# A change to a kernel

A Trainium2 kernel in Tile. Each change is traced through the code before it is run; then its result is given, and at the end why.

## The inputs

From the reference program:

~~~python
kernel_name = 'mk_seq_postln_d1_jaxref_r4_21fde0'
_drawn_inputs = setup_inputs
def setup_inputs(seed: int=0):
    np.random.seed(seed)
    _w = jnp.asarray
    def _L0_attn_setup():
        import jax, jax.numpy as jnp
        import numpy as np
        D_MODEL = 512
        NUM_HEADS = 16
        HEAD_DIM = D_MODEL // NUM_HEADS
        def _rotary(x, head_dim):
            T = x.shape[-2]
            pos = jnp.arange(T, dtype=jnp.float32)[:, None]
            dim = jnp.arange(head_dim // 2, dtype=jnp.float32)[None, :]
            angle = pos * (1.0 / jnp.power(10000.0, 2.0 * dim / head_dim))
            cos = jnp.cos(angle)
            sin = jnp.sin(angle)
            x1 = x[..., :head_dim // 2]
            x2 = x[..., head_dim // 2:]
            return jnp.concatenate([x1 * cos - x2 * sin, x2 * cos + x1 * sin], axis=-1)
        key = jax.random.key(seed)
        ks = jax.random.split(key, 9)
        B, T, D, H, HD = (2, 512, D_MODEL, NUM_HEADS, HEAD_DIM)
        s = 1.0 / np.sqrt(D)
        return {'x': jax.random.normal(ks[0], (B, T, D), jnp.float32), 'Wq': jax.random.normal(ks[1], (D, D), jnp.float32) * s, 'bq': jnp.zeros((D,), jnp.float32), 'Wk': jax.random.normal(ks[2], (D, HD), jnp.float32) * s, 'bk': jnp.zeros((HD,), jnp.float32), 'Wv': jax.random.normal(ks[3], (D, HD), jnp.float32) * s, 'bv': jnp.zeros((HD,), jnp.float32), 'Wo': jax.random.normal(ks[4], (D, D), jnp.float32) * s, 'bo': jnp.zeros((D,), jnp.float32)}
    _L0_attn_in = _L0_attn_setup()
    def _L0_ffn_setup():
        import jax, jax.numpy as jnp
        import numpy as np
        EPS = 1e-08
        def _quantize(w):
            gamma = jnp.mean(jnp.abs(w))
            return jnp.clip(jnp.round(w / (gamma + EPS)), -1.0, 1.0)
        def _bitlinear(x, w):
            return jnp.matmul(x, _quantize(w).T)
        key = jax.random.key(seed)
        k1, k2, k3, k4 = jax.random.split(key, 4)
        d, h = (512, 1408)
        x = jax.random.normal(k1, (4, 512, d), dtype=jnp.float32)
        w1 = jax.random.normal(k2, (h, d), dtype=jnp.float32)
        w2 = jax.random.normal(k3, (h, d), dtype=jnp.float32)
        w3 = jax.random.normal(k4, (d, h), dtype=jnp.float32)
        return {'x': x, 'w1': w1, 'w2': w2, 'w3': w3}
    _L0_ffn_in = _L0_ffn_setup()
    _d = {'L0_attn_x': _L0_attn_in['x'], 'L0_attn_Wq': _L0_attn_in['Wq'], 'L0_attn_bq': _L0_attn_in['bq'], 'L0_attn_Wk': _L0_attn_in['Wk'], 'L0_attn_bk': _L0_attn_in['bk'], 'L0_attn_Wv': _L0_attn_in['Wv'], 'L0_attn_bv': _L0_attn_in['bv'], 'L0_attn_Wo': _L0_attn_in['Wo'], 'L0_attn_bo': _L0_attn_in['bo'], 'L0_ffn_w1': _L0_ffn_in['w1'], 'L0_ffn_w2': _L0_ffn_in['w2'], 'L0_ffn_w3': _L0_ffn_in['w3']}
    _x0 = _d['L0_attn_x']
    _d['L0_attn_x'] = jax.random.normal(jax.random.fold_in(jax.random.key(seed), 1), (4, 512, 512), dtype=_x0.dtype)
    del _x0
    return _d
def setup_inputs(seed=0):
    import zlib
    import numpy as np
    out = dict(_drawn_inputs(seed))
    spreads = {'L0_attn_bq': (0.0, 0.553),
     'L0_attn_bk': (0.0, 0.764),
     'L0_attn_bv': (0.0, 0.1),
     'L0_attn_bo': (0.0, 0.1)}
    factors = {}
    for name, (base, spread) in spreads.items():
        noise = np.random.default_rng([zlib.crc32(name.encode()), seed]).standard_normal(out[name].shape)
        drawn = base * np.exp(spread * noise) if base else spread * noise
        out[name] = jnp.asarray(drawn.astype(out[name].dtype))
    for name, factor in factors.items():
        out[name] = (out[name] * factor).astype(out[name].dtype)
    return out
~~~

## The kernel

This version passes the check below.

~~~python
from contextlib import ExitStack
import concourse.bass as bass
import concourse.tile as tile
from concourse import mybir
from concourse.bass import ts
from concourse.masks import make_identity
from concourse._compat import with_exitstack
F32 = mybir.dt.float32
F32R = mybir.dt.float32r
BF16 = mybir.dt.bfloat16
I32 = mybir.dt.int32
AF = mybir.ActivationFunctionType
ALU = mybir.AluOpType
AX = mybir.AxisListType
PSUM = bass.MemoryType.PSUM
DRAM = bass.MemoryType.DRAM
P = 128
HD = 32
HALF = HD // 2
LN_EPS = 1e-5
Q_EPS = 1e-8
@with_exitstack
def postln_block(
    ctx: ExitStack,
    tc: tile.TileContext,
    x: bass.AP,
    xT: bass.AP,
    wq: bass.AP,
    bq: bass.AP,
    wkv: bass.AP,
    bkv: bass.AP,
    wo: bass.AP,
    bo: bass.AP,
    wf: bass.AP,
    cos: bass.AP,
    sin: bass.AP,
    out: bass.AP,
):
    nc = tc.nc
    B, T, D = x.shape
    NC = D // P
    NT = T // P
    NF = wf.shape[1]
    NG = P // HD
    SCALE = 1.0 / float(HD) ** 0.5
    W = 512
    WARM = 24
    const = ctx.enter_context(tc.tile_pool(name="const", bufs=1))
    small = ctx.enter_context(tc.tile_pool(name="small", bufs=2))
    work = ctx.enter_context(tc.tile_pool(name="work", bufs=2))
    xp = ctx.enter_context(tc.tile_pool(name="xp", bufs=8))
    hp = ctx.enter_context(tc.tile_pool(name="hp", bufs=8))
    wp = ctx.enter_context(tc.tile_pool(name="wp", bufs=4))
    esp = ctx.enter_context(tc.tile_pool(name="esp", bufs=6))
    dram = ctx.enter_context(tc.tile_pool(name="dram", bufs=1, space=DRAM))
    ps_sc = ctx.enter_context(tc.tile_pool(name="ps_sc", bufs=2, space=PSUM))
    ps_acc = ctx.enter_context(tc.tile_pool(name="ps_acc", bufs=1, space=PSUM))
    ps_mm = ctx.enter_context(tc.tile_pool(name="ps_mm", bufs=2, space=PSUM))
    pin = tc.keep_in_program_order
    def mm(out, lhsT, rhs, start, stop):
        tc.keep_in_program_order(nc.tensor.matmul(out, lhsT=lhsT, rhs=rhs, start=start, stop=stop))
    def move(out, in_):
        pin(nc.sync.dma_start(out=out, in_=in_))
    def transpose(out, in_, identity):
        tc.keep_in_program_order(nc.tensor.transpose(out, in_, identity))
    ident = const.tile([P, P], F32, name="ident")
    make_identity(nc, ident)
    ones = const.tile([P, P], F32, name="ones")
    nc.gpsimd.memset(ones, 1.0)
    ones_r = const.tile([P, P], F32R, name="ones_r")
    nc.gpsimd.memset(ones_r.bitcast(F32), 1.0)
    one_i = const.tile([P, NT], I32, name="one_i")
    nc.gpsimd.memset(one_i, 1)
    wkv_sb = const.tile([P, NC, P], F32, name="wkv_sb")
    wq_sb = const.tile([P, NC, NC, P], F32, name="wq_sb")
    wo_sb = const.tile([P, NC, D], F32, name="wo_sb")
    bq_sb = const.tile([P, NC], F32, name="bq_sb")
    bkv_sb = const.tile([P, 1], F32, name="bkv_sb")
    bo_sb = const.tile([P, D], F32, name="bo_sb")
    cos_sb = const.tile([P, T], F32, name="cos_sb")
    sin_sb = const.tile([P, T], F32, name="sin_sb")
    class Batch:
        def __init__(self):
            self.transposed = -1
            self.negm, self.mx, self.ctxT, self.qT, self.xT = {}, {}, {}, [], []
    batches = [Batch() for _ in range(B)]
    chunks = iter([(b, c) for b in range(B) for c in range(NC)])
    def load_xT(n):
        for _ in range(n):
            b, c = next(chunks, (None, None))
            if b is not None:
                batches[b].xT.append(work.tile([P, T], F32, tag="xT", name="xT", bufs=6))
                move(batches[b].xT[c], xT[b, :, c, :])
    move(wkv_sb, wkv)
    load_xT(NC)
    move(wq_sb[:, 0], wq[:, 0])
    move(bkv_sb, bkv)
    move(bq_sb, bq)
    move(cos_sb, cos)
    move(sin_sb, sin)
    for c in range(1, NC):
        move(wq_sb[:, c], wq[:, c])
    load_xT(2)
    warm = ps_mm.tile([P, P], F32, tag="mm", name="warm")
    for _ in range(WARM):
        mm(warm, ones, ones, True, True)
    kept = [[dram.tile([P, W], F32R, name=f"w{m}_{f}") for f in range(NF)] for m in range(3)]
    def quantized():
        order = ((0, False), (1, False), (0, True), (2, False), (1, True), (2, True))
        jobs = [(m, last, f) for m, last in order for f in range(NF)]
        raws, part, hi = {}, {}, {}
        def load(k):
            if k < len(jobs):
                m, _, f = jobs[k]
                raws[k] = wp.tile([P, W], F32, tag="wd", name="raw", bufs=5)
                nc.gpsimd.dma_start(out=raws[k], in_=wf[m, f])
        AHEAD = 3
        for k in range(AHEAD):
            load(k)
        for k, (m, last, f) in enumerate(jobs):
            load(k + AHEAD)
            raw = raws.pop(k)
            if not last:
                if f == 0:
                    part[m] = small.tile([P, NF], F32, tag="part", name="part", bufs=3)
                junk = work.tile([P, W], BF16, tag="th", name="junk")
                pin(nc.scalar.activation(junk, raw, AF.Abs, accum_out=part[m][:, f : f + 1]))
            else:
                if f == 0:
                    row = small.tile([P, 1], F32, tag="row", name="row")
                    nc.vector.tensor_reduce(row, part[m], AX.X, ALU.add)
                    pg = ps_mm.tile([P, 1], F32, tag="mm", name="pg")
                    mm(pg, ones, row, True, True)
                    gamma = small.tile([P, 1], F32, tag="gamma", name="gamma")
                    nc.vector.tensor_scalar(gamma, pg, 1.0 / (NF * W * P), Q_EPS, ALU.mult, ALU.add)
                    hi[m] = small.tile([P, 1], F32, tag="hi", name="hi")
                    nc.vector.tensor_scalar(hi[m], gamma, 0.5, None, ALU.mult)
                sgn = work.tile([P, W], BF16, tag="th", name="sgn")
                pin(nc.scalar.activation(sgn, raw, AF.Sign, bias=hi[m]))
                q = wp.tile([P, W], F32R, tag="wg", name="q")
                pin(nc.vector.scalar_tensor_tensor(q, raw, hi[m], sgn, ALU.is_gt, ALU.min))
                nc.gpsimd.dma_start(out=kept[m][f].bitcast(F32), in_=q.bitcast(F32))
            yield
    swap = [(i + HALF) % HD for i in range(HD)]
    def rotated(outs, src, bias, r, n, pool):
        w = work.tile([P, T], F32, tag="rot_b", name="w")
        a = work.tile([P, T], F32, tag="rot_c", name="a", bufs=1)
        if pool:
            nc.gpsimd.tensor_tensor(a[0:n], r[0:n], cos_sb[0:n], ALU.mult)
        else:
            nc.vector.scalar_tensor_tensor(a[0:n], src[0:n], bias[0:n], cos_sb[0:n], ALU.add, ALU.mult)
        nc.vector.stream_shuffle(w[0:n], r[0:n], swap)
        nc.vector.tensor_tensor(w[0:n], w[0:n], sin_sb[0:n], ALU.mult)
        for out, rows in outs:
            nc.vector.tensor_tensor(out, a[rows], w[rows], ALU.add)
    def project_in(b):
        s = batches[b]
        n = P - HD
        pk = ps_mm.tile([P, T], F32, tag="mm", name="pk")
        for c in range(NC):
            mm(pk, wkv_sb[:, c, :], s.xT[c], c == 0, c == NC - 1)
            if c == 1:
                yield -1.8
        kv = work.tile([P, T], F32, tag="rot_a", name="kv")
        nc.scalar.activation(kv, pk, AF.Identity, bias=bkv_sb)
        s.kT = work.tile([P, T], F32, tag="kT", name="kT", bufs=3)
        rotated(
            [(s.kT[0:n], slice(0, n)), (s.kT[n:P], slice(0, HD))], pk, bkv_sb, kv, n, b == 0
        )
        yield 1.8
        s.qT = []
        for c in range(NC):
            while 2 * NC + 2 <= b * NC + c and now - NT * (b * NC + c - 2 * NC - 2) < NT:
                yield 0
            pq = ps_mm.tile([P, T], F32, tag="mm", name="pq")
            for d in range(NC):
                mm(pq, wq_sb[:, c, d, :], s.xT[d], d == 0, d == NC - 1)
                if d == 1:
                    yield -1.8
            r = work.tile([P, T], F32, tag="rot_a", name="r")
            nc.scalar.activation(r, pq, AF.Identity, bias=bq_sb[:, c : c + 1])
            s.qT.append(work.tile([P, T], F32, tag="qT", name="qT", bufs=10))
            rotated(
                [(s.qT[c], slice(0, P))], pq, bq_sb[:, c : c + 1], r, P, b == 0
            )
            if c == 0:
                pv = ps_mm.tile([P, NT, HD], F32, tag="mm", name="pv")
                for t in range(NT):
                    transpose(pv[:, t, :], kv[n:P, ts(t, P)], ident[n:P, n:P])
                s.v = work.tile([P, NT, HD], F32, tag="v", name="v", bufs=3)
                nc.scalar.copy(s.v, pv)
            yield 1.8
        load_xT(NC)
    def maxima(b, c, t):
        s = batches[b]
        if t == 0:
            s.mx[c] = small.tile([P, NG, NT], F32, tag="mx", name="mx")
        for j in range(2):
            ps = ps_sc.tile([P, 2, T], F32, tag="sc", name="ps")
            for i in range(2):
                rows = ts(2 * j + i, HD)
                mm(ps[:, i, :], s.qT[c][rows, ts(t, P)], s.kT[rows, :], True, True)
            with tc.high_priority():
                nc.vector.tensor_reduce(s.mx[c][:, 2 * j : 2 * j + 2, t], ps, AX.X, ALU.max)
    def spread(b, c):
        s = batches[b]
        pm = ps_mm.tile([NG * NT, P], F32, tag="mm", name="pm")
        transpose(pm, s.mx[c].rearrange("p i t -> p (i t)"), ident)
        m = small.tile([NG * NT, 2, P], F32R, tag="m", name="m")
        mH, mL = m[:, 0, :], m[:, 1, :]
        nc.scalar.mul(mH, pm, -1.0)
        nc.vector.scalar_tensor_tensor(mL, pm, -1.0, mH.bitcast(F32), ALU.mult, ALU.subtract)
        s.negm[c] = work.tile([P, T], F32R, tag="negm", name="negm", bufs=3)
        yield
        rows = dram.tile([2, NG, T], F32, tag="rows", name="rows", bufs=3)
        move(rows.rearrange("n i (t k) -> (i t) n k", k=P), m.bitcast(F32))
        yield
        for n in range(2):
            move(s.negm[c].bitcast(F32).rearrange("(i r) k -> i r k", r=HD)[:, n], rows[n])
        yield
    def scores(b, c, t):
        s = batches[b]
        pss = []
        for j in range(2):
            ps = ps_sc.tile([P, 2, T], F32, tag="sc", name="ps")
            pss.append(ps)
            for i in range(2):
                rows = ts(2 * j + i, HD)
                mm(ps[:, i, :], s.kT[rows, ts(t, P)], s.qT[c][rows, :], True, False)
        for j, ps in enumerate(pss):
            for i in range(2):
                rows = slice(HD * (2 * j + i), HD * (2 * j + i) + 2)
                mm(ps[:, i, :], ones_r[rows, :], s.negm[c][rows, :], False, True)
        es = []
        for j, ps in enumerate(pss):
            e = esp.tile([P, 2, T], F32, tag="es", name="es")
            with tc.high_priority():
                nc.scalar.activation(e, ps, AF.Exp, scale=SCALE)
            es.append(e)
        if b > 0:
            if t == 0:
                s.first = es
            elif t == 1:
                s.total = [work.tile([P, 2, T], F32, tag=f"total{j}", name="total", bufs=1) for j in range(2)]
                for j in range(2):
                    nc.gpsimd.tensor_tensor(s.total[j], s.first[j], es[j], ALU.add)
            else:
                for j in range(2):
                    nc.gpsimd.tensor_tensor(s.total[j], s.total[j], es[j], ALU.add)
        return es
    def columns(out, left, right, start, stop):
        for i in range(NG):
            mm(out[ts(i, HD), :], left, right[i // 2][:, i % 2, :], start, stop)
    def weigh(b, c, t, es):
        s = batches[b]
        if t == 0:
            s.acc = ps_acc.tile([P, T], F32, tag="acc", name="acc")
            s.ctxT[c] = work.tile([P, T], F32, tag="ctxT", name="ctxT", bufs=6)
        columns(s.acc, s.v[:, t, :], es, t == 0, t == NT - 1)
        if b == 0:
            if t == 0:
                s.den = ps_acc.tile([P, T], F32, tag="den", name="den")
            columns(s.den, ones[:, 0:HD], es, t == 0, t == NT - 1)
        if t == NT - 1:
            nc.scalar.copy(s.ctxT[c], s.acc)
    def normalize(b, c):
        s = batches[b]
        if b > 0:
            s.den = ps_acc.tile([P, T], F32, tag="den", name="den")
            columns(s.den, ones[:, 0:HD], s.total, True, True)
        sums = work.tile([P, T], F32, tag="sums", name="sums", bufs=1)
        nc.scalar.copy(sums, s.den)
        yield
        flat = [dram.tile([NG, T], F32, tag=f"flat{i}", name="flat", bufs=3) for i in range(2)]
        move(flat[0], sums.rearrange("(i r) k -> i r k", r=HD)[:, 0])
        yield
        few = small.tile([P, NG * T // P], F32, tag="few", name="few")
        move(few, flat[0].rearrange("i (r j) -> (i r) j", r=HD))
        yield
        pin(nc.vector.reciprocal(few, few))
        move(flat[1].rearrange("i (r j) -> (i r) j", r=HD), few)
        yield
        rden = work.tile([P, T], F32, tag="rden", name="rden", bufs=1)
        for i in range(NG):
            move(rden[ts(i, HD), :], flat[1][i].partition_broadcast(HD))
        yield
        pin(nc.gpsimd.tensor_tensor(s.ctxT[c], s.ctxT[c], rden, ALU.mult))
        yield
    def layernorm(hs, mv):
        n = len(hs)
        v, y, a, shift = (
            small.tile([P, NT], F32, tag=f"ln{k}", name="ln")[:, 0:n] for k in range(4)
        )
        half = small.tile([P, NT], I32, tag="half", name="half")[:, 0:n]
        nc.vector.tensor_scalar(v, mv[:, :, 1], LN_EPS, None, ALU.add)
        nc.vector.tensor_tensor(half, v.bitcast(I32), one_i[:, 0:n], ALU.logical_shift_right)
        nc.vector.tensor_scalar(y.bitcast(I32), half, -1.0, float(0x5F3759DF), ALU.mult, ALU.add)
        for _ in range(3):
            nc.vector.tensor_tensor(a, y, y, ALU.mult)
            nc.vector.scalar_tensor_tensor(a, a, -0.5, v, ALU.mult, ALU.mult)
            nc.vector.scalar_tensor_tensor(y, a, 1.5, y, ALU.add, ALU.mult)
        nc.vector.scalar_tensor_tensor(shift, mv[:, :, 0], -1.0, y, ALU.mult, ALU.mult)
        for t, h in enumerate(hs):
            nc.scalar.activation(h, h, AF.Identity, bias=shift[:, t : t + 1], scale=y[:, t : t + 1])
    def stats(h, mv, t):
        st = small.tile([P, 6], F32, tag="st", name="st", bufs=4)
        nc.vector.bn_stats(st, h)
        nc.vector.bn_aggr(mv[:, t, :], st)
    def load_x(b):
        batches[b].x = []
        for t in range(NT):
            xt = xp.tile([P, D], F32, tag="x", name="xt")
            move(xt, x[b, ts(t, P), :])
            nc.gpsimd.tensor_tensor(xt, xt, bo_sb, ALU.add)
            batches[b].x.append(xt)
        yield
    def split(head, tail, whole):
        nc.scalar.copy(head, whole)
        nc.vector.tensor_tensor(tail, whole, head.bitcast(F32), ALU.subtract)
    def load_weight(m, f):
        tag, bufs = ("wd", 5) if m == 2 else ("wg", 4)
        w = wp.tile([P, W], F32R, tag=tag, name=tag, bufs=bufs)
        move(w.bitcast(F32), kept[m][f].bitcast(F32))
        return w
    def project_out(b):
        s = batches[b]
        s.transposed = 0
        mv = small.tile([P, NT, 2], F32, tag="mv", name="mv")
        for t in range(NT):
            po = ps_mm.tile([P, D], F32, tag="mm", name="po")
            for c in range(NC):
                mm(po, s.ctxT[c][:, ts(t, P)], wo_sb[:, c, :], c == 0, c == NC - 1)
                if c == 1:
                    yield -1.8
            nc.vector.tensor_tensor(s.x[t], s.x[t], po, ALU.add)
            stats(s.x[t], mv, t)
            if t == NT - 1:
                layernorm(s.x, mv)
                ready = slot + 3
            yield 1.8
        while slot < ready or (b and not batches[b - 1].y_done):
            yield 0
        s.y = [work.tile([P, NC, T], F32R, tag=f"y{i}", name=f"y{i}", bufs=1) for i in range(2)]
        s.y_done = False
        for t in range(NT):
            pt = ps_mm.tile([P, NC, P], F32, tag="mm", name="pt")
            for c in range(NC):
                transpose(pt[:, c, :], s.x[t][:, ts(c, P)], ident)
            split(s.y[0][:, :, ts(t, P)], s.y[1][:, :, ts(t, P)], pt)
            s.transposed = t + 1
            yield 0.9
        s.w = [load_weight(m, 0) for m in range(2)] + [load_weight(0, 1)]
        fill.add(feed_forward(b))
    def feed_forward(b):
        s = batches[b]
        mv = small.tile([P, NT, 2], F32, tag="mv2", name="mv2")
        after = [(m, f) for f in range(NF) for m in range(2)][3:]
        parts = [range(f, min(f + 4, NF)) for f in range(0, NF, 4)]
        w3 = [[] for _ in parts]
        th = {}
        def product(k, m):
            w = s.w.pop(0).rearrange("p (c m) -> p c m", c=NC)
            if after:
                s.w.append(load_weight(*after.pop(0)))
            if len(w3[k]) < len(parts[k]):
                w3[k].append(load_weight(2, parts[k][len(w3[k])]))
            g = ps_mm.tile([P, T], F32, tag="mm", name="gu")
            for c in range(NC):
                for i, part in enumerate(s.y):
                    mm(g, w[:, c, :], part[:, c, :], c == 0 and i == 0, c == NC - 1 and i == 1)
            return g
        def gate(k, f):
            th[f] = work.tile([P, T], F32, tag="th", name="th")
            nc.scalar.activation(th[f], product(k, 0), AF.Tanh, scale=0.5)
        for k, fs in enumerate(parts):
            h = []
            for f in fs:
                if f not in th:
                    gate(k, f)
                    yield 1.9
                up = product(k, 1)
                hw = work.tile([P, T], F32, tag="hw", name="hw")
                nc.vector.scalar_tensor_tensor(hw, th[f], 1.0, up, ALU.add, ALU.mult)
                h.append([hp.tile([P, T], F32R, tag="h", name=f"h{i}") for i in range(2)])
                split(*h[-1], hw)
                s.y_done = f == NF - 1
                yield 1.9
            if fs[-1] + 1 < NF:
                gate(k + 1, fs[-1] + 1)
                yield 1.9
            for t in range(NT):
                while fs[-1] + 1 == NF and b + 1 < B and 0 <= batches[b + 1].transposed <= t:
                    yield 0
                po = ps_mm.tile([P, D], F32, tag="mm", name="po")
                for n, w in enumerate(w3[k]):
                    for i in range(2):
                        mm(
                            po,
                            h[n][i][:, ts(t, P)],
                            w,
                            n == 0 and i == 0,
                            n == len(fs) - 1 and i == 1,
                        )
                nc.vector.scalar_tensor_tensor(s.x[t], po, 0.5, s.x[t], ALU.mult, ALU.add)
                if fs[-1] + 1 == NF:
                    stats(s.x[t], mv, t)
                    if b + 1 == B:
                        layernorm(s.x[t : t + 1], mv[:, t : t + 1, :])
                        late.append((slot + 1, store(b, t)))
                    elif t == NT - 1:
                        layernorm(s.x, mv)
                yield 0.24 * 2 * len(fs)
        if b + 1 < B:
            for t in range(NT):
                late.append((slot + 2, store(b, t)))
    def store(b, t):
        move(out[b, ts(t, P), :], batches[b].x[t])
        yield
    class Fill:
        def __init__(self):
            self.gens, self.urgent, self.due, self.turn, self.open = [], [], 0.0, True, None
        def add(self, gen):
            self.gens.append(gen)
        def next_of(self, gens):
            while gens:
                length = next(gens[0], None)
                if length is not None:
                    self.open = gens if length < 0 else None
                    return abs(length)
                gens.pop(0)
            return None
        def one(self):
            if self.open is not None:
                return self.next_of(self.open)
            kinds = (self.urgent, self.gens) if self.turn else (self.gens, self.urgent)
            for gens in kinds:
                length = self.next_of(gens)
                if length:
                    self.turn = gens is self.gens
                    return length
            return 0
        def draw(self, us):
            self.due += us
            least = us > 0
            while least or self.due > 0.9:
                least = False
                length = self.one()
                if not length:
                    self.due = 0.0
                    break
                self.due -= length
    fill = Fill()
    weights = quantized()
    def quantize(n):
        for _ in range(n):
            next(weights, None)
    steps = [(b, c, t) for b in range(B) for c in range(NC) for t in range(NT)]
    LEAD = 6
    PER = NC * NT
    late = []
    slot = 0
    now = -1
    def next_slot(us):
        nonlocal slot
        slot += 1
        fill.draw(us)
        for entry in list(late):
            if slot >= entry[0] and next(entry[1], "end") == "end":
                late.remove(entry)
    def find_maxima(n):
        if n >= len(steps):
            return
        b, c, t = steps[n]
        while len(batches[b].qT) <= c:
            fill.one()
        maxima(b, c, t)
        if t == NT - 1:
            late.append((slot + (1 if now < 0 else 2), spread(b, c)))
    def feed(b):
        fill.urgent.append(project_out(b))
        yield
    fill.add(project_in(0))
    while not batches[0].qT:
        fill.one()
    for b in range(1, B):
        fill.add(project_in(b))
    for n in range(LEAD):
        find_maxima(n)
        quantize(2)
        next_slot(3.0)
        if n == 0:
            move(wo_sb, wo.rearrange("(c p) m -> p c m", p=P))
            move(bo_sb, bo.partition_broadcast(P))
    last = None
    for n, (b, c, t) in enumerate(steps):
        now = n
        pace = (1.8, 4.0, 4.8, 4.6)[b]
        es = scores(b, c, t)
        if last is not None:
            weigh(*last)
        last = (b, c, t, es)
        if t == NT - 1:
            begin = slot + (4 if b else 3)
            late.append((begin, normalize(b, c)))
            if c == NC - 1:
                late.append((begin + 6, feed(b)))
                late.append((slot + 4, load_x(b)))
        next_slot(0.4 * pace if b else 0)
        find_maxima(n + LEAD)
        quantize(4)
        next_slot(0.6 * pace if b else pace)
    weigh(*last)
    while late:
        next_slot(3.0)
    while fill.gens or fill.urgent or late:
        next_slot(4.0)
def kernel(
    L0_attn_x, L0_attn_Wq, L0_attn_bq, L0_attn_Wk, L0_attn_bk, L0_attn_Wv, L0_attn_bv,
    L0_attn_Wo, L0_attn_bo, L0_ffn_w1, L0_ffn_w2, L0_ffn_w3,
):
    import numpy as np
    import concourse.bacc as bacc
    from concourse.bass_utils import run_bass_kernel_spmd
    f32 = np.float32
    B, T, D = L0_attn_x.shape
    F = L0_ffn_w1.shape[0]
    NC, NF = D // P, F // P
    pos = np.arange(T, dtype=f32)[:, None]
    dim = np.arange(HALF, dtype=f32)[None, :]
    angle = pos * (f32(1.0) / np.power(f32(10000.0), f32(2.0) * dim / f32(HD)))
    c, s = np.cos(angle).T, np.sin(angle).T
    cos = np.tile(np.concatenate([c, c]), (P // HD, 1))
    sin = np.tile(np.concatenate([-s, s]), (P // HD, 1))
    def tiles(w):
        return np.asarray(w).reshape(NF, P, NC, P).transpose(0, 3, 2, 1).reshape(NF, P, D)
    wk, wv = np.asarray(L0_attn_Wk), np.asarray(L0_attn_Wv)
    bk, bv = np.asarray(L0_attn_bk), np.asarray(L0_attn_bv)
    ins = {
        "x": L0_attn_x,
        "xT": np.asarray(L0_attn_x).reshape(B, T, NC, P).transpose(0, 3, 2, 1),
        "wq": np.asarray(L0_attn_Wq).reshape(NC, P, NC, P).transpose(1, 2, 0, 3),
        "bq": np.asarray(L0_attn_bq).reshape(-1, P).T,
        "wkv": np.concatenate([wk, wk, wk, wv], axis=1).reshape(NC, P, P).transpose(1, 0, 2),
        "bkv": np.concatenate([bk, bk, bk, bv])[:, None],
        "wo": L0_attn_Wo,
        "bo": L0_attn_bo,
        "wf": np.stack(
            [tiles(L0_ffn_w1), tiles(L0_ffn_w2), np.asarray(L0_ffn_w3).T.reshape(NF, P, D)]
        ),
        "cos": cos,
        "sin": sin,
    }
    nc = bacc.Bacc("TRN2", target_bir_lowering=False, num_devices=1)
    arrays, args = {}, []
    for name, a in ins.items():
        a = np.ascontiguousarray(a)
        arrays[f"in_{name}"] = a
        args.append(
            nc.dram_tensor(f"in_{name}", a.shape, mybir.dt.from_np(a.dtype), kind="ExternalInput").ap()
        )
    args.append(nc.dram_tensor("out_0", L0_attn_x.shape, F32, kind="ExternalOutput").ap())
    with tile.TileContext(nc) as tc:
        postln_block(tc, *args)
    r = run_bass_kernel_spmd(nc, [arrays], core_ids=[0])
    return r.results[0]["out_0"]
~~~

## The check

Each version is built for the chip and then run in the instruction-level simulator with its race detector on. The run must end, and the outputs must be finite and agree with the reference within bounds. A version can fail by a data race, a semaphore race, a deadlock, NaN or inf, wrong values, a read of memory that it has not written, or a refusal by the build. The simulator fills memory that was never written with NaN and refuses most reads of bytes that still belong to an earlier tile. Tile gives a tile its slot at its first write; tiles of one tag take their slots in the order in which the code first writes them, while other ready work may be reordered; a deadlock over slots is found when the kernel is built. The race detector takes semaphore waits and drains, with what follows from them, as order. Queue order serves between TensorE's matmuls and transposes, except in the row-tile case below; on another engine it does not order a compute instruction's write after an earlier compute instruction's read, whatever the distance. It also counts as data races, when nothing orders them, two engines on one PSUM bank and 32-partition quadrant, reads included; two matmuls from different row tiles of one tiling mode into one bank and quadrant; and two Pool instructions in which different Q7 cores both read or both write the same 16 partitions, the cores being counted from each operand's start partition. A wait on an engine's compute instruction covers its earlier compute instructions. Most reads of SBUF or PSUM bytes last written under another tensor's name are refused, padding included.

## Change 1, to the kernel above

~~~diff
--- before.py
+++ after.py
@@ -71,18 +71,20 @@
     nc.gpsimd.memset(ones_r.bitcast(F32), 1.0)
     one_i = const.tile([P, NT], I32, name="one_i")
     nc.gpsimd.memset(one_i, 1)
-    wkv_sb = const.tile([P, NC, P], F32, name="wkv_sb")
-    wq_sb = const.tile([P, NC, NC, P], F32, name="wq_sb")
+    wkv_sb = hp.tile([P, NC, P], F32, tag="h", name="wkv_sb")
+    wq_sb = [hp.tile([P, NC, P], F32, tag="h", name="wq_sb") for _ in range(NC)]
+    cos_sb = hp.tile([P, T], F32, tag="h", name="cos_sb")
+    sin_sb = hp.tile([P, T], F32, tag="h", name="sin_sb")
     wo_sb = const.tile([P, NC, D], F32, name="wo_sb")
     bq_sb = const.tile([P, NC], F32, name="bq_sb")
     bkv_sb = const.tile([P, 1], F32, name="bkv_sb")
     bo_sb = const.tile([P, D], F32, name="bo_sb")
-    cos_sb = const.tile([P, T], F32, name="cos_sb")
-    sin_sb = const.tile([P, T], F32, name="sin_sb")
     class Batch:
         def __init__(self):
             self.transposed = -1
-            self.negm, self.mx, self.ctxT, self.qT, self.xT = {}, {}, {}, [], []
+            self.negm, self.mx, self.ctxT, self.xT = {}, {}, {}, []
+            self.qd, self.q = {}, {}
+            self.done = 0
     batches = [Batch() for _ in range(B)]
     chunks = iter([(b, c) for b in range(B) for c in range(NC)])
     def load_xT(n):
@@ -93,13 +95,13 @@
                 move(batches[b].xT[c], xT[b, :, c, :])
     move(wkv_sb, wkv)
     load_xT(NC)
-    move(wq_sb[:, 0], wq[:, 0])
+    move(wq_sb[0], wq[:, 0])
     move(bkv_sb, bkv)
     move(bq_sb, bq)
     move(cos_sb, cos)
     move(sin_sb, sin)
     for c in range(1, NC):
-        move(wq_sb[:, c], wq[:, c])
+        move(wq_sb[c], wq[:, c])
     load_xT(2)
     warm = ps_mm.tile([P, P], F32, tag="mm", name="warm")
     for _ in range(WARM):
@@ -142,6 +144,9 @@
                 nc.gpsimd.dma_start(out=kept[m][f].bitcast(F32), in_=q.bitcast(F32))
             yield
     swap = [(i + HALF) % HD for i in range(HD)]
+    def halves(head, tail, whole):
+        nc.scalar.copy(head, whole)
+        nc.gpsimd.tensor_tensor(tail, whole, head.bitcast(F32), ALU.subtract)
     def rotated(outs, src, bias, r, n, pool):
         w = work.tile([P, T], F32, tag="rot_b", name="w")
         a = work.tile([P, T], F32, tag="rot_c", name="a", bufs=1)
@@ -159,49 +164,67 @@
         pk = ps_mm.tile([P, T], F32, tag="mm", name="pk")
         for c in range(NC):
             mm(pk, wkv_sb[:, c, :], s.xT[c], c == 0, c == NC - 1)
-            if c == 1:
-                yield -1.8
         kv = work.tile([P, T], F32, tag="rot_a", name="kv")
         nc.scalar.activation(kv, pk, AF.Identity, bias=bkv_sb)
         s.kT = work.tile([P, T], F32, tag="kT", name="kT", bufs=3)
         rotated(
             [(s.kT[0:n], slice(0, n)), (s.kT[n:P], slice(0, HD))], pk, bkv_sb, kv, n, b == 0
         )
-        yield 1.8
-        s.qT = []
+        s.kr = work.tile([P, T], F32R, tag="kr", name="kr", bufs=3)
+        nc.scalar.copy(s.kr, s.kT)
+        low = slice(P // 2, P)
+        nc.gpsimd.tensor_tensor(s.kr[low], s.kT[low], s.kr[low].bitcast(F32), ALU.subtract)
+        yield 3.6
         for c in range(NC):
-            while 2 * NC + 2 <= b * NC + c and now - NT * (b * NC + c - 2 * NC - 2) < NT:
-                yield 0
             pq = ps_mm.tile([P, T], F32, tag="mm", name="pq")
             for d in range(NC):
-                mm(pq, wq_sb[:, c, d, :], s.xT[d], d == 0, d == NC - 1)
-                if d == 1:
-                    yield -1.8
+                mm(pq, wq_sb[c][:, d, :], s.xT[d], d == 0, d == NC - 1)
             r = work.tile([P, T], F32, tag="rot_a", name="r")
             nc.scalar.activation(r, pq, AF.Identity, bias=bq_sb[:, c : c + 1])
-            s.qT.append(work.tile([P, T], F32, tag="qT", name="qT", bufs=10))
-            rotated(
-                [(s.qT[c], slice(0, P))], pq, bq_sb[:, c : c + 1], r, P, b == 0
-            )
+            q = work.tile([P, T], F32, tag="q", name="q")
+            rotated([(q, slice(0, P))], pq, bq_sb[:, c : c + 1], r, P, b == 0)
+            q2 = work.tile([P, 2, T], F32R, tag="q2", name="q2")
+            halves(q2[:, 0, :], q2[:, 1, :], q)
+            s.done = c + 1
+            late.append((slot + 3, store_q(b, c, q, q2)))
             if c == 0:
                 pv = ps_mm.tile([P, NT, HD], F32, tag="mm", name="pv")
                 for t in range(NT):
                     transpose(pv[:, t, :], kv[n:P, ts(t, P)], ident[n:P, n:P])
                 s.v = work.tile([P, NT, HD], F32, tag="v", name="v", bufs=3)
                 nc.scalar.copy(s.v, pv)
-            yield 1.8
+            yield 3.6
         load_xT(NC)
-    def maxima(b, c, t):
-        s = batches[b]
-        if t == 0:
+    def store_q(b, c, q, q2):
+        whole = dram.tile([P, T], F32, tag="qw", name="qw", bufs=B * NC)
+        parts = dram.tile([NG, 2, HD, T], F32R, tag="qp", name="qp", bufs=B * NC)
+        move(whole, q)
+        for i in range(NG):
+            move(
+                parts[i].rearrange("n r t -> r n t").bitcast(F32), q2[ts(i, HD)].bitcast(F32)
+            )
+        batches[b].qd[c] = (whole, parts)
+        yield
+    def load_q(b, c):
+        q = batches[b].q[c] = work.tile([P, T], F32, tag="qT", name="qT", bufs=3)
+        move(q, batches[b].qd[c][0])
+    def load_head(b, c, i):
+        q = work.tile([P, T], F32R, tag="qr", name="qr", bufs=5)
+        for n in range(2):
+            move(
+                q[ts(n, P // 2)].bitcast(F32),
+                batches[b].qd[c][1][i].rearrange("n r t -> (n r) t").bitcast(F32),
+            )
+        return q
+    def maximum(b, c, i, t, q, own):
+        s = batches[b]
+        if i == 0 and t == 0:
             s.mx[c] = small.tile([P, NG, NT], F32, tag="mx", name="mx")
-        for j in range(2):
-            ps = ps_sc.tile([P, 2, T], F32, tag="sc", name="ps")
-            for i in range(2):
-                rows = ts(2 * j + i, HD)
-                mm(ps[:, i, :], s.qT[c][rows, ts(t, P)], s.kT[rows, :], True, True)
-            with tc.high_priority():
-                nc.vector.tensor_reduce(s.mx[c][:, 2 * j : 2 * j + 2, t], ps, AX.X, ALU.max)
+        pool, tag = (ps_acc, "den") if own else (ps_mm, "mm")
+        ps = pool.tile([P, T], F32, tag=tag, name="pmax")
+        mm(ps, q[:, ts(t, P)], s.kr, True, True)
+        with tc.high_priority():
+            nc.vector.tensor_reduce(s.mx[c][:, i, t : t + 1], ps, AX.X, ALU.max)
     def spread(b, c):
         s = batches[b]
         pm = ps_mm.tile([NG * NT, P], F32, tag="mm", name="pm")
@@ -226,7 +249,7 @@
             pss.append(ps)
             for i in range(2):
                 rows = ts(2 * j + i, HD)
-                mm(ps[:, i, :], s.kT[rows, ts(t, P)], s.qT[c][rows, :], True, False)
+                mm(ps[:, i, :], s.kT[rows, ts(t, P)], s.q[c][rows, :], True, False)
         for j, ps in enumerate(pss):
             for i in range(2):
                 rows = slice(HD * (2 * j + i), HD * (2 * j + i) + 2)
@@ -257,12 +280,13 @@
             s.acc = ps_acc.tile([P, T], F32, tag="acc", name="acc")
             s.ctxT[c] = work.tile([P, T], F32, tag="ctxT", name="ctxT", bufs=6)
         columns(s.acc, s.v[:, t, :], es, t == 0, t == NT - 1)
-        if b == 0:
-            if t == 0:
-                s.den = ps_acc.tile([P, T], F32, tag="den", name="den")
-            columns(s.den, ones[:, 0:HD], es, t == 0, t == NT - 1)
         if t == NT - 1:
             nc.scalar.copy(s.ctxT[c], s.acc)
+    def count(b, c, t, es):
+        s = batches[b]
+        if t == 0:
+            s.den = ps_acc.tile([P, T], F32, tag="den", name="den")
+        columns(s.den, ones[:, 0:HD], es, t == 0, t == NT - 1)
     def normalize(b, c):
         s = batches[b]
         if b > 0:
@@ -330,14 +354,12 @@
             po = ps_mm.tile([P, D], F32, tag="mm", name="po")
             for c in range(NC):
                 mm(po, s.ctxT[c][:, ts(t, P)], wo_sb[:, c, :], c == 0, c == NC - 1)
-                if c == 1:
-                    yield -1.8
             nc.vector.tensor_tensor(s.x[t], s.x[t], po, ALU.add)
             stats(s.x[t], mv, t)
             if t == NT - 1:
                 layernorm(s.x, mv)
                 ready = slot + 3
-            yield 1.8
+            yield 3.6
         while slot < ready or (b and not batches[b - 1].y_done):
             yield 0
         s.y = [work.tile([P, NC, T], F32R, tag=f"y{i}", name=f"y{i}", bufs=1) for i in range(2)]
@@ -418,20 +440,17 @@
         yield
     class Fill:
         def __init__(self):
-            self.gens, self.urgent, self.due, self.turn, self.open = [], [], 0.0, True, None
+            self.gens, self.urgent, self.due, self.turn = [], [], 0.0, True
         def add(self, gen):
             self.gens.append(gen)
         def next_of(self, gens):
             while gens:
                 length = next(gens[0], None)
                 if length is not None:
-                    self.open = gens if length < 0 else None
-                    return abs(length)
+                    return length
                 gens.pop(0)
             return None
         def one(self):
-            if self.open is not None:
-                return self.next_of(self.open)
             kinds = (self.urgent, self.gens) if self.turn else (self.gens, self.urgent)
             for gens in kinds:
                 length = self.next_of(gens)
@@ -441,9 +460,7 @@
             return 0
         def draw(self, us):
             self.due += us
-            least = us > 0
-            while least or self.due > 0.9:
-                least = False
+            while self.due > 0.9:
                 length = self.one()
                 if not length:
                     self.due = 0.0
@@ -456,48 +473,71 @@
             next(weights, None)
     steps = [(b, c, t) for b in range(B) for c in range(NC) for t in range(NT)]
     LEAD = 6
-    PER = NC * NT
     late = []
     slot = 0
     now = -1
-    def next_slot(us):
+    heads = {}
+    HEADS = 3
+    def due():
         nonlocal slot
         slot += 1
-        fill.draw(us)
         for entry in list(late):
             if slot >= entry[0] and next(entry[1], "end") == "end":
                 late.remove(entry)
-    def find_maxima(n):
-        if n >= len(steps):
+    def ask(k):
+        for n in range(len(heads), min(k + 1, len(steps))):
+            b, c, i = steps[n]
+            if c not in batches[b].qd:
+                break
+            heads[n] = load_head(b, c, i)
+    def find_maxima(k, t, own=False):
+        if k >= len(steps):
             return
-        b, c, t = steps[n]
-        while len(batches[b].qT) <= c:
-            fill.one()
-        maxima(b, c, t)
-        if t == NT - 1:
+        b, c, i = steps[k]
+        if t == 0:
+            ask(k + HEADS)
+            while k not in heads:
+                if batches[b].done <= c:
+                    fill.one()
+                due()
+                ask(k)
+        maximum(b, c, i, t, heads[k], own)
+        if i == NG - 1 and t == NT - 1:
             late.append((slot + (1 if now < 0 else 2), spread(b, c)))
     def feed(b):
         fill.urgent.append(project_out(b))
         yield
     fill.add(project_in(0))
-    while not batches[0].qT:
-        fill.one()
     for b in range(1, B):
         fill.add(project_in(b))
+    for _ in range(3):
+        fill.one()
+        due()
     for n in range(LEAD):
-        find_maxima(n)
-        quantize(2)
-        next_slot(3.0)
+        for t in range(NT):
+            find_maxima(n, t)
+            if t % 2:
+                fill.draw(2.0)
+                due()
         if n == 0:
             move(wo_sb, wo.rearrange("(c p) m -> p c m", p=P))
             move(bo_sb, bo.partition_broadcast(P))
+        if n == 2:
+            load_q(0, 0)
+        quantize(1)
     last = None
     for n, (b, c, t) in enumerate(steps):
         now = n
-        pace = (1.8, 4.0, 4.8, 4.6)[b]
+        part = (2.2, 4.0, 4.8, 4.6)[b] / 3
+        if t == 1 and n + NT <= len(steps) - 1:
+            load_q(*steps[n + NT - 1][:2])
+        find_maxima(n + LEAD, 0, b > 0)
         es = scores(b, c, t)
         if last is not None:
             weigh(*last)
+        find_maxima(n + LEAD, 1)
+        if last is not None and last[0] == 0:
+            count(*last)
         last = (b, c, t, es)
         if t == NT - 1:
             begin = slot + (4 if b else 3)
@@ -505,15 +545,18 @@
             if c == NC - 1:
                 late.append((begin + 6, feed(b)))
                 late.append((slot + 4, load_x(b)))
-        next_slot(0.4 * pace if b else 0)
-        find_maxima(n + LEAD)
-        quantize(4)
-        next_slot(0.6 * pace if b else pace)
+        fill.draw(part)
+        due()
+        find_maxima(n + LEAD, 2, b > 0)
+        quantize(3)
+        fill.draw(part)
+        find_maxima(n + LEAD, 3)
+        fill.draw(part)
+        due()
     weigh(*last)
-    while late:
-        next_slot(3.0)
     while fill.gens or fill.urgent or late:
-        next_slot(4.0)
+        fill.draw(3.0)
+        due()
 def kernel(
     L0_attn_x, L0_attn_Wq, L0_attn_bq, L0_attn_Wk, L0_attn_bk, L0_attn_Wv, L0_attn_bv,
     L0_attn_Wo, L0_attn_bo, L0_ffn_w1, L0_ffn_w2, L0_ffn_w3,
~~~

### Trace

1. The diff, hunk by hunk, with B=4, NC=NT=NG=4, NF=11.
 - `wkv_sb`, four `wq_sb` tiles, `cos_sb` and `sin_sb` move from `const` to `hp`, tag "h", 8 slots of 2 KiB. `Batch` gains `qd`, `q`, `done` and loses `qT`.
 - The `wq` loads are re-indexed.
 - New helper `halves`: a Scalar copy, then a Pool subtract.
 - `project_in`: mid-product yields go, `kr` (3 slots), `q` (2) and `q2` (2) arrive, and the loop `while 2 * NC + 2 <= b * NC + c and now - ...` is removed.
 - New `store_q`, `load_q` (tag qT, 3), `load_head` (tag qr, 5) and `maximum`, which takes one bank from "mm" or "den".
 - `scores` reads `s.q[c]`. `count` is split out of `weigh`.
 - `project_out` and `Fill` lose the half units.
 - `next_slot` becomes `due` plus explicit `fill.draw`. The lead-in and main loop are rewritten with new paces.

2. Weights in tag "h". Seven setup tiles are written, leaving one of 8 slots. The first `h` tiles of `feed_forward(0)` need the setup tiles released, so every `project_in` must be traced earlier. `fill.gens` holds projections 0 to 3 and `next_of` works only on `gens[0]`. `feed_forward(0)` is appended behind them by `fill.add(feed_forward(b))`. All readers of `wkv_sb`, `wq_sb`, `cos_sb` and `sin_sb` therefore precede it.

3. Space, per partition. Removed: 2+8+2+2 KiB from `const`, and qT falls from 20 to 6 KiB. Added: kr 6, q 4, q2 8, qr 10 KiB. That is 28 off and 28 on, so the sum does not grow. PSUM is still ps_sc 4 banks, ps_acc 2, ps_mm 2, which is 8.

4. Values of the new maximum. `parts[i]` is [2, 32, T] and is loaded twice, so `qr` rows are head, tail, head, tail of one head. `kr` rows 0-63 hold two copies of the rounded k. Rows 64-127 hold two copies of the remainder, from the subtract over `low`. The 128-row product is (head+tail)·k_head + (head+tail)·k_tail, the score of that head. Each `mx[c][:, i, t]` is written before `spread`, which is queued at i=3, t=3.

5. Are heads loaded before use? The three opening `fill.one()` calls give pk, pq0 and pq1, with `slot` going 0, 1, 2 to 3. `store_q(0,0)` is due at slot 1+3=4. `find_maxima(0, 0)` finds no head, calls `due()` (slot 4), the store sets `qd`, and `ask(0)` loads it. At most four heads (k to k+3) are live in 5 slots. For `load_q`, chunk 0 is loaded in the lead-in, then chunks 1, 2, 3 at n=1, 5, 9. Three slots serve, since chunk 0 is last read at n=3.

6. The removed guard: what else did it hold back? `kT`, `v` and `kr` have 3 slots each for 4 batches. `project_in(3)` needs the slot of `kT(0)`, last read by `scores(0,3,3)` at n=15, and of `v(0)`, last read by `weigh(0,3,3)`, traced at n=16. The question is at which n units of `project_in(3)` are traced. Each `project_in` is five units of 3.6: k, q0, q1, q2, q3. Units 1-5 belong to batch 0, 6-10 to batch 1, 11-15 to batch 2, and 16 is the k unit of batch 3.

7. Lead-in count. Three units come first. Then there are 12 draws of 2.0, a unit being taken while `self.due > 0.9`. `due` after each draw: -1.6 (unit), 0.4, -1.2 (unit), 0.8, -0.8 (unit), -2.4 (unit), -0.4, -2.0 (unit), 0, -1.6 (unit), 0.4, -1.2 (unit). That is seven units, ten in all, so the units of batches 0 and 1 are complete.

8. Main loop. `part` is 2.2/3 = 0.733, three draws per step. From -1.2, unit 11 comes at draw 3 (due 1.0, then -2.6). From -2.6, five draws give 1.067, so unit 12 is at draw 8. The later ones also take five draws each: unit 13 at 13, 14 at 18, 15 at 23, 16 at 28, 17 at 33. For unit 16, -2.333 + 5·0.733 = 1.33 passes 0.9 while four draws give 0.6. For unit 17, -2.267 + 3.667 = 1.4 passes while four give 0.67. Draw 28 is the first of n=9 and draw 33 the last of n=10. `done` is already 4 for batches 0 and 1, so no forced `fill.one()` moves this later, and one could only make it earlier.

9. Unit 16, n=9. pk(3) is computed, `kv` takes a rot_a slot, and `a` takes the only rot_c slot (`bufs=1`), releasing pk. The writes into `s.kT` for batch 3 need a fourth kT slot. Slots hold kT(0), kT(1), kT(2), and kT(0) is read by matmuls traced up to n=15. The write waits, and `a` stays held because that write reads it.

10. Unit 17, end of n=10. pq takes one of two "mm" banks. Since `b == 0` is false, `rotated` starts with `scalar_tensor_tensor(a[0:n], src[0:n], ...)`, which reads pq and needs the rot_c slot still held. pq stays. Then `c == 0`: the four transposes into `pv` take the other bank. Its only reader is `nc.scalar.copy(s.v, pv)`, whose tile needs a fourth v slot. v(0) is still read by `weigh` of n=11 to 16. pv stays too.

11. n=11 starts with `find_maxima(17, 0, b > 0)`. `own` is False in batch 0, so `maximum` asks for `ps_mm`, tag "mm". Both banks are held by pq and pv. Can TensorE pass over this matmul to reach `scores(0,2,3)`? `mm` wraps every matmul in `tc.keep_in_program_order` and `transpose` does the same, so it cannot. The cycle: maximum 17 waits for pq or pv; pq waits on rot_c, then on the kT(3) write, then on scores at n=15; pv waits on v(3), then on weigh at n=16; both stand behind maximum 17.

12. Did the earlier code avoid this by its own count? It had two units first (k, q0). The lead-in of 18 µs gives five more and batch 0 at 1.8 per step, 28.8 µs, gives about eight, reaching unit 15. The guard also held q1 of batch 3 to now≥16. Its k unit for batch 3 thus fell at about the end of batch 0. The new 24 + 35.2 µs and three opening units remove that margin, so the constants agree.

13. Remaining places. `count(*last)` is traced before `normalize` copies `s.den`, which starts at least three slots later. In batch 0 no maximum uses "den". The Pool subtract on `kr[low]` reads and writes the same start partition, 64. `q2` and `q` are read by stores three slots later, before their tag wraps. Nothing here fails sooner.

14. Weighing. The slot cycle of steps 9 to 11 follows from program order and slot counts, not from timing, and is met while the kernel is built, before any value is computed. No other fault was found ahead of it. The forecast is a deadlock over slots around n=11, with batch 3 projected while batch 0 still holds kT and v.

Verdict before the run: it deadlocks (chance of passing: 6 in 100).

### Result

The version deadlocked.

~~~text
DeadlockException: Deadlock detected!
Tile raw_1314 (needed by I-1315, InstDMACopy from kernel.py::118) is waiting for a slot of tag 'wd' of pool 'wp' (bufs=5); all of that tag's slots are held by raw_1208, raw_1215, raw_1222, raw_1305, raw_1310.
Tile kT_1289 (needed by I-1295, InstTensorTensor from kernel.py::160) is waiting for a slot of tag 'kT' (without tag= or offset=, a tile's tag is its name) of pool 'work' (bufs=3); all of that tag's slots are held by kT_195, kT_383, kT_633.
Tile pmax_1414 (needed by I-1415, InstMatmult from kernel.py::61) is waiting for a slot of tag 'mm' of pool 'ps_mm' (bufs=2); all of that tag's slots are held by pq_1384, pv_1401.
Tile v_1406 (needed by I-1407, InstTensorCopy from kernel.py::195) is waiting for a slot of tag 'v' (without tag= or offset=, a tile's tag is its name) of pool 'work' (bufs=3); all of that tag's slots are held by v_228, v_429, v_781.
Tile a_1393 (needed by I-1394, InstTensorScalarPtr from kernel.py::156) is waiting for a slot of tag 'rot_c' of pool 'work' (bufs=1); all of that tag's slots are held by a_1291.
If the tiles on a line above must be live at the same time, raise bufs= for their tag or give some of them another tag.
  line 605, in kernel: with tile.TileContext(nc) as tc:
~~~

## Trying a fix

Steps 9 to 11 found it: `kT_1289` and `v_1406` lack a fourth slot, so `pq_1384` and `pv_1401` keep both "mm" banks and `pmax_1414` stops TensorE. Batch 3's projection must wait for `now` 16. There, `find_maxima(n + LEAD, 0, b > 0)` likewise asks for "den" before `count(0,3,3)`.

~~~diff
--- before.py
+++ after.py
@@ -162,4 +162,6 @@
         s = batches[b]
         n = P - HD
+        while b > 2 and now < NC * NT:
+            yield 0
         pk = ps_mm.tile([P, T], F32, tag="mm", name="pk")
         for c in range(NC):
@@ -532,5 +534,5 @@
         if t == 1 and n + NT <= len(steps) - 1:
             load_q(*steps[n + NT - 1][:2])
-        find_maxima(n + LEAD, 0, b > 0)
+        find_maxima(n + LEAD, 0, n > NC * NT)
         es = scores(b, c, t)
         if last is not None:
~~~

Draws at n=16 follow the last scores and weigh of batch 0, so kT, kr and v free slots by earlier work. The first "den" maximum now follows the copy of batch 0's last `s.den`. No space is added. The risk is later filling: stores of batches 0 and 1 must precede `load_x(2)` and `load_x(3)` on the sync queue; counts put them near n=46 and n=63, before n=48 and the drain. Chance of passing: 77 in 100.

The patched version passed the check.

The run confirms that no slot cycle is left and that the values agree; on a chip the patched version was not run. The `now` guard cures the reported cycle for the check. No run tested the "den" hunk alone, nor the forecast's slots for the stores. Given up are batch 3's projection during batch 0 and one "den" maximum at n=16, which uses "mm". A fourth slot for `kT` and `v` would remove the reported waits too, if the space allows it, but it would leave the "den" request at n=16; no run tested it.

## Why change 1 failed

The rule comes from the message and the code: a tile whose tag has no free slot waits for an earlier tile's last access, here its last reader, and `tc.keep_in_program_order` stops TensorE from passing a blocked matmul.

Before the change, 1.8 per step brought batch 3's k unit only to about n=16. The deleted loop alone was not enough for `v`: it held batch 3's q0 to now≥12, while batch 0's `v` is read by the `weigh` traced at n=16. The pace supplied the rest.

The second cycle, read from the code and shown by no run, has the same rule with one slot: a new tile must not be asked for ahead of the old tile's remaining matmuls. Before the change only `s.den` used "den", so no maximum could ask for that bank between its matmuls and its copy.

On a chip. The build stops while the instructions are being ordered, so no program exists and nothing reaches a chip.

The trace in hindsight. Steps 9 to 11 decided it and hold; so do the recounts in steps 7 and 8: seven units in the lead-in, then unit 16 at draw 28 and unit 17 at draw 33.

Step 13 looked for "den" only within batch 0. At n=16 `find_maxima(n + LEAD, 0, b > 0)` takes that single bank while batch 0's last sums still need `count(*last)` for step 15, issued later in the same pass. The patched version turns that request to "mm" through `n > NC * NT`. Its next "den" maximum, at t=2, comes after `normalize` has issued the copy of the sums.

The "wd" line was not foreseen. The message does not say what keeps those five tiles, but with the patches in the build ends, so they were likely held up behind the cycle.

To carry over. When a change removes a gate on, or alters the pace of, work that runs ahead, count at which step each producer first writes a tag with fewer slots than batches, and compare that with the last reader of the oldest tile. Do the same where a single-slot tag gains a new user, checking whether the old tile's remaining matmuls are issued after the new tile's first write on an engine kept in program order.
